# Folding the two halo matmuls of the local band into one, with combined edge tiles prepared by GpSimd during attention

A Trainium2 kernel in raw Bass, reviewed for correctness before it was run.

## The reference

~~~python
import numpy as np
import jax
import jax.numpy as jnp
def _softmax(x, axis=-1):
    return jax.nn.softmax(x, axis=axis)
def _gelu(x):
    return jax.nn.gelu(x, approximate=True)
def _silu(x):
    return jax.nn.silu(x)
def _sigmoid(x):
    return jax.nn.sigmoid(x)
def _layernorm(x, axis=-1, eps=1e-05):
    m = jnp.mean(x, axis=axis, keepdims=True)
    v = jnp.var(x, axis=axis, keepdims=True)
    return (x - m) / jnp.sqrt(v + eps)
def _scatter_add(tgt, idx, src, axis=0):
    return tgt.at[idx].add(src)
def _segment_sum(src, seg, n):
    return jax.ops.segment_sum(src, seg, n)
kernel_name = 'mk_seq_preln_d1_jaxref_r4_e9fa6a'
def setup_inputs(seed: int=0):
    np.random.seed(seed)
    _w = jnp.asarray
    def _L0_attn_setup():
        import jax, jax.numpy as jnp
        import numpy as np
        DIM = 256
        NUM_HEADS = 16
        HEAD_DIM = DIM // NUM_HEADS
        TAU = 1.0
        LAMBDA_JUMP = 0.6
        LAMBDA_LOCAL = 0.4
        MIN_ENTROPY = 0.5
        WINDOW = 3
        EPS = 1e-10
        def local_diffusion_kernel(seq_len, strength, window=WINDOW):
            i = jnp.arange(seq_len)
            d = i[:, None] - i[None, :]
            k = jnp.where(jnp.abs(d) <= window, jnp.exp(-d.astype(jnp.float32) ** 2 / (2.0 * strength ** 2)), 0.0)
            return k / (k.sum(axis=-1, keepdims=True) + EPS)
        key = jax.random.key(seed)
        ks = jax.random.split(key, 9)
        scale = 0.02
        x = jax.random.normal(ks[0], (2, 512, DIM), dtype=jnp.float32)
        Wq = jax.random.normal(ks[1], (DIM, DIM), dtype=jnp.float32) * scale
        bq = jax.random.normal(ks[2], (DIM,), dtype=jnp.float32) * scale
        Wk = jax.random.normal(ks[3], (DIM, DIM), dtype=jnp.float32) * scale
        bk = jax.random.normal(ks[4], (DIM,), dtype=jnp.float32) * scale
        Wv = jax.random.normal(ks[5], (DIM, DIM), dtype=jnp.float32) * scale
        bv = jax.random.normal(ks[6], (DIM,), dtype=jnp.float32) * scale
        Wo = jax.random.normal(ks[7], (DIM, DIM), dtype=jnp.float32) * scale
        bo = jax.random.normal(ks[8], (DIM,), dtype=jnp.float32) * scale
        return {'x': x, 'Wq': Wq, 'bq': bq, 'Wk': Wk, 'bk': bk, 'Wv': Wv, 'bv': bv, 'Wo': Wo, 'bo': bo}
    _L0_attn_in = _L0_attn_setup()
    def _L0_ffn_setup():
        import jax, jax.numpy as jnp
        import numpy as np
        key = jax.random.key(seed)
        ks = jax.random.split(key, 6)
        B, L, D, E = (4, 512, 256, 4)
        H = 4 * D
        x = jax.random.normal(ks[0], (B, L, D), dtype=jnp.float32)
        rW1 = jax.random.normal(ks[1], (D, 2 * D), dtype=jnp.float32) * (2.0 / D) ** 0.5
        rb1 = jnp.zeros((2 * D,), dtype=jnp.float32)
        rW2 = jax.random.normal(ks[2], (2 * D, E), dtype=jnp.float32) * (2.0 / (2 * D)) ** 0.5
        rb2 = jnp.zeros((E,), dtype=jnp.float32)
        We1 = jax.random.normal(ks[3], (E, D, H), dtype=jnp.float32) * (2.0 / D) ** 0.5
        be1 = jnp.zeros((E, H), dtype=jnp.float32)
        We2 = jax.random.normal(ks[4], (E, H, D), dtype=jnp.float32) * (2.0 / H) ** 0.5
        be2 = jnp.zeros((E, D), dtype=jnp.float32)
        return {'x': x, 'rW1': rW1, 'rb1': rb1, 'rW2': rW2, 'rb2': rb2, 'We1': We1, 'be1': be1, 'We2': We2, 'be2': be2}
    _L0_ffn_in = _L0_ffn_setup()
    _d = {'L0_attn_x': _L0_attn_in['x'], 'L0_attn_Wq': _L0_attn_in['Wq'], 'L0_attn_bq': _L0_attn_in['bq'], 'L0_attn_Wk': _L0_attn_in['Wk'], 'L0_attn_bk': _L0_attn_in['bk'], 'L0_attn_Wv': _L0_attn_in['Wv'], 'L0_attn_bv': _L0_attn_in['bv'], 'L0_attn_Wo': _L0_attn_in['Wo'], 'L0_attn_bo': _L0_attn_in['bo'], 'L0_ffn_rW1': _L0_ffn_in['rW1'], 'L0_ffn_rb1': _L0_ffn_in['rb1'], 'L0_ffn_rW2': _L0_ffn_in['rW2'], 'L0_ffn_rb2': _L0_ffn_in['rb2'], 'L0_ffn_We1': _L0_ffn_in['We1'], 'L0_ffn_be1': _L0_ffn_in['be1'], 'L0_ffn_We2': _L0_ffn_in['We2'], 'L0_ffn_be2': _L0_ffn_in['be2']}
    _x0 = _d['L0_attn_x']
    _d['L0_attn_x'] = jax.random.normal(jax.random.fold_in(jax.random.key(seed), 1), (2, 2048, 256), dtype=_x0.dtype)
    del _x0
    return _d
def reference(L0_attn_x, L0_attn_Wq, L0_attn_bq, L0_attn_Wk, L0_attn_bk, L0_attn_Wv, L0_attn_bv, L0_attn_Wo, L0_attn_bo, L0_ffn_rW1, L0_ffn_rb1, L0_ffn_rW2, L0_ffn_rb2, L0_ffn_We1, L0_ffn_be1, L0_ffn_We2, L0_ffn_be2):
    def _L0_attn_ref(x, Wq, bq, Wk, bk, Wv, bv, Wo, bo):
        import jax, jax.numpy as jnp
        import numpy as np
        DIM = 256
        NUM_HEADS = 16
        HEAD_DIM = DIM // NUM_HEADS
        TAU = 1.0
        LAMBDA_JUMP = 0.6
        LAMBDA_LOCAL = 0.4
        MIN_ENTROPY = 0.5
        WINDOW = 3
        EPS = 1e-10
        def local_diffusion_kernel(seq_len, strength, window=WINDOW):
            i = jnp.arange(seq_len)
            d = i[:, None] - i[None, :]
            k = jnp.where(jnp.abs(d) <= window, jnp.exp(-d.astype(jnp.float32) ** 2 / (2.0 * strength ** 2)), 0.0)
            return k / (k.sum(axis=-1, keepdims=True) + EPS)
        B, S, D = x.shape
        H, hd = (NUM_HEADS, HEAD_DIM)
        Q = (x @ Wq.T + bq).reshape(B, S, H, hd).transpose(0, 2, 1, 3)
        K = (x @ Wk.T + bk).reshape(B, S, H, hd).transpose(0, 2, 1, 3)
        V = (x @ Wv.T + bv).reshape(B, S, H, hd).transpose(0, 2, 1, 3)
        scores = jnp.einsum('bhqd,bhkd->bhqk', Q, K) / (TAU * np.sqrt(hd).astype(np.float32))
        A = jax.nn.softmax(scores, axis=-1)
        entropy = -jnp.sum(A * jnp.log(A + EPS), axis=-1, keepdims=True)
        stable = jax.lax.stop_gradient((entropy >= MIN_ENTROPY).astype(A.dtype))
        A = stable * A + (1.0 - stable) * jax.lax.stop_gradient(A)
        L = local_diffusion_kernel(S, LAMBDA_LOCAL)
        A_stable = LAMBDA_JUMP * A + (1.0 - LAMBDA_JUMP) * L[None, None, :, :]
        out = jnp.einsum('bhqk,bhkd->bhqd', A_stable, V)
        out = out.transpose(0, 2, 1, 3).reshape(B, S, D)
        return out @ Wo.T + bo
    def _L0_ffn_ref(x, rW1, rb1, rW2, rb2, We1, be1, We2, be2):
        import jax, jax.numpy as jnp
        import numpy as np
        E = We1.shape[0]
        top_k = min(2, E)
        rh = jax.nn.gelu(x @ rW1 + rb1, approximate=False)
        router_logits = rh @ rW2 + rb2
        router_probs = jax.nn.softmax(router_logits, axis=-1)
        expert_weights, expert_indices = jax.lax.top_k(router_probs, top_k)
        one_hot = jax.nn.one_hot(expert_indices, E, dtype=x.dtype)
        token_mask = one_hot.sum(axis=2)
        combine_w = (one_hot * expert_weights[..., None]).sum(axis=2)
        out = jnp.zeros_like(x)
        for e in range(E):
            xi = x * token_mask[..., e:e + 1]
            h = jax.nn.gelu(xi @ We1[e] + be1[e], approximate=False)
            yo = h @ We2[e] + be2[e]
            out = out + yo * combine_w[..., e:e + 1]
        return out
    x = L0_attn_x
    x = x + _L0_attn_ref(_layernorm(x, axis=-1), L0_attn_Wq, L0_attn_bq, L0_attn_Wk, L0_attn_bk, L0_attn_Wv, L0_attn_bv, L0_attn_Wo, L0_attn_bo)
    x = x + _L0_ffn_ref(_layernorm(x, axis=-1), L0_ffn_rW1, L0_ffn_rb1, L0_ffn_rW2, L0_ffn_rb2, L0_ffn_We1, L0_ffn_be1, L0_ffn_We2, L0_ffn_be2)
    return x
_drawn_inputs = setup_inputs
def setup_inputs(seed=0):
    import zlib
    import numpy as np
    out = dict(_drawn_inputs(seed))
    spreads = {'L0_ffn_rb1': (0.0, 0.1),
     'L0_ffn_rb2': (0.0, 0.1),
     'L0_ffn_be1': (0.0, 0.1),
     'L0_ffn_be2': (0.0, 0.1)}
    factors = {'L0_attn_Wq': 8.0,
     'L0_attn_bq': 22.08,
     'L0_attn_Wk': 8.0,
     'L0_attn_bk': 64.0,
     'L0_attn_bv': 2.794}
    for name, (base, spread) in spreads.items():
        noise = np.random.default_rng([zlib.crc32(name.encode()), seed]).standard_normal(out[name].shape)
        drawn = base * np.exp(spread * noise) if base else spread * noise
        out[name] = jnp.asarray(drawn.astype(out[name].dtype))
    for name, factor in factors.items():
        out[name] = (out[name] * factor).astype(out[name].dtype)
    return out
~~~

## The kernel before

This version passed the check below.

Parts that the change does not touch are left out, as marked.

~~~python
from contextlib import ExitStack
import numpy as np
import concourse.bass as bass
from concourse import mybir
F32 = mybir.dt.float32
F32R = mybir.dt.float32r
BF16 = mybir.dt.bfloat16
ALU = mybir.AluOpType
ACT = mybir.ActivationFunctionType
AXIS = mybir.AxisListType
I32 = mybir.dt.int32
U32 = mybir.dt.uint32
P = 128
BATCH, SEQ, DIM = 2, 2048, 256
HEADS = 16
HD = DIM // HEADS
TOKENS = BATCH * SEQ
TILES = TOKENS // P
BT = 4
BLOCK = BT * P
BLOCKS = TOKENS // BLOCK
BPS = SEQ // BLOCK
ST = SEQ // P
KD = DIM // P
NHEADS = BATCH * HEADS
EXPERTS, HIDDEN, RHID = 4, 1024, 512
MH = HIDDEN // P
MR = RHID // P
JUMP, LOCAL_STRENGTH, WINDOW, EPS = 0.6, 0.4, 3, 1e-10
LN_EPS = 1e-5
PIECES = 2
Q_ROWS, K_ROWS = (0, 1, 0), (0, 0, 1)
STACK = HD * len(Q_ROWS)
SROWS = STACK + PIECES
ROW_TILES = 2
ROW_TILE = P // ROW_TILES
SPLIT = SEQ // ROW_TILES
STACK_ROWS = ROW_TILE + SROWS
STACK_DMAS = 2 * ROW_TILES * len(Q_ROWS)
WIN = P + 2 * WINDOW
BAND = BT * WIN + 2 * WINDOW
LOOK = 21
SHIFT_AT = 12
QUAD = 32
PER_TOKEN = 2
SLOTS = 512
ST_TILES = SLOTS // P
HALF_TILE = SLOTS // 2
REGION = TOKENS
XS_ROWS = EXPERTS * REGION + SLOTS
GATE_AT, ID_AT, ROW = DIM, DIM + EXPERTS, DIM + 8
CHUNK = 512
W_CHUNKS = 2 * DIM * HIDDEN // (P * CHUNK)
STEPS = TOKENS // HALF_TILE
HALF_TILES = PER_TOKEN * TOKENS // HALF_TILE + EXPERTS - 1
EARLY = PER_TOKEN * SEQ // SLOTS - EXPERTS + 1
SINGLES = EXPERTS + (HALF_TILES - EXPERTS) % 2
LATE = (HALF_TILES - SINGLES) // 2 - EARLY
PAIRS = EARLY + LATE
MOE_TILES = PAIRS + SINGLES
TILE_COL = list(range(EARLY))
# ... lines 62 to 64 left out
TILE_BT = [BT if col < PAIRS else BT // 2 for col in TILE_COL]
BT_UPTO = [sum(TILE_BT[:n]) for n in range(MOE_TILES + 1)]
def ds(start, size):
    return bass.ds(start, size)
def twice(engine, pairs, body):
    with engine.Fori(0, pairs - 1) as i:
        body(i, False)
    body(pairs - 1, True)
def wait_apart(engine, count, sem, value, held, held_value):
    if isinstance(value, int):
        engine.wait_ge(sem, value)
    else:
        engine.reg_mov(count, value)
        engine.wait_ge(held, held_value)
        engine.wait_ge(sem, count)
def load_stack(sp, dram, which, rows, stack, n, split, signal):
    for h in range(ROW_TILES):
        toks = slice(h * SPLIT, (h + 1) * SPLIT) if split else slice(0, SEQ)
        for j, c in enumerate(rows):
            row = h * ROW_TILE + j * HD
            sp.dma_start(stack[row:row + HD, :].bitcast(F32),
                         dram["qk_pieces"][which, ds(n, 1), :, c, toks].squeeze(0)).then_inc(signal, 16)
def load_max(sp, dram, q_stack, k_stack, n, signal):
    load_stack(sp, dram, 0, Q_ROWS, q_stack, n, False, signal)
    load_stack(sp, dram, 1, K_ROWS, k_stack, n, True, signal)
def load_score(sp, dram, q_stack, k_stack, n, signal):
    load_stack(sp, dram, 0, Q_ROWS, q_stack, n, True, signal)
    load_stack(sp, dram, 1, K_ROWS, k_stack, n, False, signal)
def mix_heads(nc, keep, out, i, m):
    b, kt = i // BPS, (i % BPS) * BT
    band, o, v = keep["band"], *(keep[n].rearrange("p b t h d -> p b t (h d)")[:, b, :, m * P:(m + 1) * P] for n in "ov")
    for t in range(BT):
        nc.tensor.matmul(out[:, t * P:(t + 1) * P], o[:, kt + t, :], keep["jump"][:], start=t == 0, stop=False)
    for t in range(BT):
        q0, q1 = max(0, t * P - WINDOW), min(BLOCK, (t + 1) * P + WINDOW)
        c0 = t * WIN + q0 - (t * P - WINDOW)
        nc.tensor.matmul(out[:, q0:q1], v[:, kt + 1 + t, :], band[:, c0:c0 + q1 - q0],
                         start=False, stop=False)
    for at, q0, c0 in ((kt, 0, BT * WIN), (kt + BT + 1, BLOCK - WINDOW, BT * WIN + WINDOW)):
        last = nc.tensor.matmul(out[:, q0:q0 + WINDOW], v[:, at, :], band[:, c0:c0 + WINDOW],
                                start=False, stop=q0 > 0)
    return last
def project(nc, ctx, dram, keep, block):
    def sb(name, shape, dt=F32):
        return ctx.enter_context(nc.sbuf_tensor(name, shape, dt))
    def sem(name):
        return ctx.enter_context(nc.semaphore(name))
    x_sb, v_sb, ident, max_q, max_k = (keep[n] for n in ("x", "v", "ident", "max_q0", "max_k0"))
    w = {"q": sb("w_q", [P, KD, DIM]), "k": sb("w_k", [P, KD, DIM]), "v": keep["w_v"]}
    bias_v, xnT = keep["bias_v"], keep["xnT"]
    bias_qk = sb("bias_qk", [P, 2, KD])
    half = sb("half", [P, BT])
    stats = [sb(f"stats{u}", [P, BT, 6]) for u in range(2)]
    mv = [sb(f"mv{u}", [P, BT, 2]) for u in range(2)]
    var = [sb(f"var{u}", [P, BT]) for u in range(2)]
    rstd = [sb(f"rstd{u}", [P, BT]) for u in range(2)]
    xn = [sb(f"xn{u}", [P, BT, DIM]) for u in range(2)]
    pieces = [sb(f"pieces{u}", [P, 2, KD, PIECES, BLOCK], F32R) for u in range(2)]
    psum = keep["psum"]
    ps_t = psum[:, 0:2, :]
    ps_qk = [psum[:, 4 + j, :] for j in range(2 * KD)]
    QK = 2 * KD
    ident_in, weights_in, pool_set = sem("ident_in"), sem("weights_in"), sem("pool_set")
    biases_in = keep["biases_in"]
    x_in = [sem(f"x_in{u}") for u in range(2)]
    stats_done, mv_done, var_ready, rstd_ready = sem("stats_done"), sem("mv_done"), sem("var_ready"), sem("rstd_ready")
# ... lines 131 to 134 left out
    def peeled(engine, body):
        body(0, True, False)
        with engine.Fori(1, pairs - 1) as i:
            body(i, False, False)
        body(pairs - 1, False, True)
    @block.sync
    def _(sp):
# ... lines 142 to 151 left out
        for dst, src in ((bias_qk[:, 0, :], dram["bq"]), (bias_qk[:, 1, :], dram["bk"]),
                         (bias_v[:], dram["bv"].rearrange("(o f) -> o f", o=1).partition_broadcast(P)),
                         (keep["jump"][:], dram["jump"])):
            sp.dma_start(dst, src).then_inc(biases_in, 16)
# ... lines 156 to 160 left out
        for seq in range(BATCH):
            with sp.Fori(seq * BPS // 2, (seq + 1) * BPS // 2) as i:
                for u in range(2):
                    n = 2 * i + u
                    for qk in range(2):
                        for m in range(KD):
                            sp.wait_ge(piece_lo, QK * n + 2 * qk + m + 1)
                            head = seq * HEADS + m * (HEADS // KD)
                            dst = dram["qk_pieces"][qk, head:head + HEADS // KD, :, :, ds((n % BPS) * BLOCK, BLOCK)]
                            sp.dma_start(dst.rearrange("h d c t -> (h d) c t"),
                                         pieces[u][:, qk, m, :, :].bitcast(F32)).then_inc(stored[u], 16)
            for u in range(2):
                sp.wait_ge(stored[u], 16 * QK * (seq + 1) * BPS // 2)
            if seq == 0:
                load_max(sp, dram, max_q, max_k, 0, first_stack)
    @block.gpsimd
    def _(pool):
        nc.gpsimd.memset(half[:], -0.5).then_inc(pool_set, 1)
        nc.gpsimd.memset(v_sb[:, :, 0], 0.0).then_inc(pool_set, 1)
        nc.gpsimd.memset(v_sb[:, :, ST + 1], 0.0).then_inc(pool_set, 1)
        pool.wait_ge(pool_set, 3)
        with pool.Fori(0, pairs) as i:
            for u in range(2):
                pool.wait_ge(var_ready, 2 * i + u + 1)
                nc.gpsimd.tensor_tensor(rstd[u][:], var[u][:], half[:], ALU.pow).then_inc(rstd_ready, 1)
    @block.vector
    def _(dve):
# ... lines 188 to 281 left out
def attend(nc, ctx, dram, keep, block):
    def sb(name, shape, dt=F32):
        return ctx.enter_context(nc.sbuf_tensor(name, shape, dt))
    def sem(name):
        return ctx.enter_context(nc.semaphore(name))
# ... lines 287 to 309 left out
    CH = BPS
    CHUNKS = (0, 2, 1, 3)
    RING = 3
    UNITS = CH * ST + 2
    HEADS_AT = 1
    def unit(n, kb, c, ends=False):
        after = (kb > HEADS_AT + 1) + (kb > SHIFT_AT + 1 and not ends)
        return n * UNITS, CH * kb + c + after
    def heads_unit(n):
        return n * UNITS, CH * (HEADS_AT + 2)
    def shift_unit(n):
        return n * UNITS, CH * (SHIFT_AT + 2) + 1
    def count_of(at):
        return at[0] + at[1] + 1
    def bank_of(at):
        return ps_s[at[1] % RING]
    SHIFT_DMAS = PIECES * ROW_TILES
    PARTS = 2
# ... lines 328 to 332 left out
    QK = 2 * KD
# ... lines 334 to 349 left out
    PV_OPEN = 2
    SCORE_ONES = 2 * ROW_TILES
    POOL_SET = SCORE_ONES + 2
    VB = 2
    BANKS = VB * BLOCKS
    SHIFT_HALF = 2 * (ST + 1)
    FIRST_SCORES = 2 * LOOK - CH
    V_AHEAD = 2
    def v_tiles_before(half):
        spread = V_AHEAD + half * (TILES - 2 - V_AHEAD) // (FIRST_SCORES - 1)
        return spread if half < FIRST_SCORES else min(TILES, TILES - 2 + half - FIRST_SCORES)
    BANKS_BEFORE_SHIFT = v_tiles_before(SHIFT_HALF) // 2
    ps_v = [ps_s[r % VB] for r in range(BANKS - 1)] + [ps_o]
    def v_tiles(b, vb):
        return v_sb[:, ds(b // BPS, 1), ds(1 + (b % BPS) * BT + 2 * vb, 2), :, :].squeeze(1)
    @block.sync
    def _(sp):
# ... lines 367 to 383 left out
        load_shift(0)
        sp.dma_start(keep["band"][:], dram["band"][0]).then_inc(keep["band_in"], 16)
        def load_chunk(n):
            sp.dma_start(w_raw[:], dram["we"][ds(n, 1)].squeeze(0)).then_inc(w_in, 16)
# ... lines 388 to 392 left out
        pad_slots(NHEADS)
        sp.dma_start(dram["out"][TOKENS:, :], dram["pads"][:, 0:DIM]).then_inc(pads_in, 16)
        load_chunk(0)
        def body(i, last):
# ... lines 397 to 411 left out
        twice(sp, pairs, body)
    @block.gpsimd
    def _(pool):
        for u in range(2):
            pool.wait_ge(stored[u], 16 * QK * BLOCKS // 2)
        pool.wait_ge(biases_in, 16 * 5)
        for u in range(2):
            for h in range(ROW_TILES):
                row = h * ROW_TILE
                nc.gpsimd.memset(score_k[u][row + QUAD:row + SROWS, :].bitcast(F32), 1.0).then_inc(ones_set, 1)
                pool.wait_ge(ones_set, ROW_TILES * u + h + 1)
        for u in range(2):
            nc.gpsimd.memset(v_ones[u][:], 1.0).then_inc(ones_set, 1)
            pool.wait_ge(ones_set, SCORE_ONES + u + 1)
        nc.gpsimd.memset(heads_sb[:], 1.0).then_inc(o_copied, 1)
        pool.wait_ge(o_copied, 1)
        def stage(n, u):
            nc.gpsimd.tensor_copy(v_ones[u][:, :, 0:HD], v_sb[:, n // HEADS, 1:ST + 1, n % HEADS, :]
                                  ).then_inc(v_in, 1)
        def add_bias(b):
            for vb in range(VB):
                pool.wait_ge(v_copied, VB * b + vb + 1)
                nc.gpsimd.tensor_tensor(v_tiles(b, vb), v_tiles(b, vb),
                                        bias_v[:].rearrange("p (o h d) -> p o h d", o=1, d=HD)
                                        .broadcast_to([P, 2, HEADS, HD]), ALU.add).then_inc(v_biased, 1)
        with pool.Fori(0, BPS) as b:
            add_bias(b)
        pool.wait_ge(v_biased, VB * BPS)
        stage(0, 0)
        pool.wait_ge(v_in, 1)
        stage(1, 1)
        with pool.Fori(BPS, BLOCKS) as b:
            add_bias(b)
        pool.wait_ge(v_biased, VB * BLOCKS)
        pool.wait_ge(route_in, 16 * 5)
        nc.gpsimd.tensor_copy(w_r1_hi[:], w_r1[:]).then_inc(route_split, 1)
        pool.wait_ge(route_split, 1)
        nc.gpsimd.tensor_tensor(w_r1_lo[:], w_r1[:], w_r1_hi[:].bitcast(F32), ALU.subtract).then_inc(route_split, 1)
        pool.wait_ge(route_split, 2)
        nc.gpsimd.tensor_tensor(x_sb[:], x_sb[:], bias_o[:].unsqueeze(1).broadcast_to([P, TILES, DIM]),
                                ALU.add).then_inc(route_split, 1)
        pool.wait_ge(route_split, 3)
        def split_shift(m):
            pool.wait_ge(shift_step, m + 1)
            if m == 1:
                pool.wait_ge(first_tr, 1)
            elif m > 1:
                pool.wait_ge(s_ready, count_of(shift_unit(m - 2)))
            nc.gpsimd.tensor_copy(shift[:, 0, :], neg_max[:]).then_inc(shift_hi, 1)
            pool.wait_ge(shift_hi, m + 1)
            nc.gpsimd.tensor_tensor(shift[:, 1, :], neg_max[:], shift[:, 0, :].bitcast(F32), ALU.subtract
                                    ).then_inc(shift_ready, 1)
        def normalise(n):
            tok = heads_tok[:].rearrange("p (c b e) -> p c b e", c=BT, b=BPS)
            inv = inv_sum[:].rearrange("p (c b) -> p c b", c=BT)
            pool.wait_ge(inv_ready, n + 1)
            out = o_sb[:, (n - 1) // HEADS, :, (n - 1) % HEADS, :] if n > 0 else keep["spare"]
            out = out.rearrange("p (b c) d -> p c b d", c=BT)
            nc.gpsimd.tensor_tensor(out, tok[:, :, :, 0:HD], inv.unsqueeze(3).broadcast_to([P, BT, BPS, HD]),
                                    ALU.mult).then_inc(tok_used, 1)
        def split_chunk(n):
            pool.wait_ge(w_in, 16 * (n + 1))
            pool.wait_ge(w_stored, 16 * (n + 1))
            nc.gpsimd.tensor_copy(w_pair[:, 0, :], w_raw[:]).then_inc(w_hi, 1)
            pool.wait_ge(w_hi, n + 1)
            nc.gpsimd.tensor_tensor(w_pair[:, 1, :], w_raw[:], w_pair[:, 0, :].bitcast(F32), ALU.subtract
                                    ).then_inc(w_lo, 1)
        pool.sem_inc(w_stored, 16)
        for n in range(NHEADS):
            split_chunk(n)
            normalise(n)
            if n + 1 < NHEADS:
                split_shift(n + 1)
            if n + 2 < NHEADS:
                pool.wait_ge(pv_done, ST * (n + 1) + PV_OPEN)
                pool.wait_ge(v_in, n + 2)
                stage(n + 2, n % 2)
        normalise(NHEADS)
    @block.vector
    def _(dve):
        def maxima(g, t):
            for p in range(2):
                dve.wait_ge(m_ready, 2 * g + p + 1)
                nc.vector.tensor_reduce(part_max[:, t, p:p + 1], ps_m[p].rearrange("q b f -> q (b f)"),
                                        axis=AXIS.X, op=ALU.max).then_inc(m_read, 1)
        def split_shift(m):
            dve.wait_ge(m_read, 2 * ST * (m + 1))
            if not isinstance(m, int) or m > 0:
                dve.wait_ge(shift_ready, m)
            nc.vector.tensor_reduce(neg_max[:], part_max[:], axis=AXIS.X, op=ALU.max, negate=True
                                    ).then_inc(shift_step, 1)
            dve.wait_ge(shift_step, m + 1)
        def invert(n):
            tok = heads_tok[:].rearrange("p (c b e) -> p c b e", c=BT, b=BPS)
            inv = inv_sum[:].rearrange("p (c b) -> p c b", c=BT)
            dve.wait_ge(exp_done, count_of(heads_unit(n)))
            nc.vector.reciprocal(inv, tok[:, :, :, HD]).then_inc(inv_ready, 1)
        for t in range(ST):
            maxima(t, t)
        split_shift(0)
        dve.wait_ge(shift_step, 1)
        nc.vector.tensor_copy(shift[:, 0, :], neg_max[:]).then_inc(shift_hi, 1)
# ... lines 514 to 530 left out
        dve.wait_ge(last_copied, 1)
        tok = heads_tok[:].rearrange("p (c b e) -> p c b e", c=BT, b=BPS)
        nc.vector.reciprocal(inv_sum[:].rearrange("p (c b) -> p c b", c=BT), tok[:, :, :, HD]).then_inc(inv_ready, 1)
    @block.scalar
    def _(act):
        act.sem_inc(pv_done, PV_OPEN)
        def exp(n, kb, c, ends):
            at, chunk = unit(n, kb, c, ends), CHUNKS[c]
            if c == 0:
                act.wait_ge(pv_done, ST * n + kb - 1 + PV_OPEN)
            act.wait_ge(s_ready, count_of(at))
            nc.scalar.activation(probs[kb % 2][:, chunk * BLOCK:(chunk + 1) * BLOCK], bank_of(at), ACT.Exp,
                                 scale=float(HD) ** -0.5).then_inc(exp_done, 1)
        def copy_shift(at):
            act.wait_ge(s_ready, count_of(at))
            nc.scalar.activation(shift_row[:], bank_of(at)[0:PIECES * ST, 0:P], ACT.Copy).then_inc(exp_done, 1)
        def copy_tok(n):
            if not isinstance(n, int) or n > 0:
# ... lines 549 to 554 left out
        def copy_v(b, vb, bank):
            act.wait_ge(v_ready, VB * b + vb + 1)
            nc.scalar.activation(v_tiles(b, vb), bank.rearrange("p (t h d) -> p t h d", t=2, d=HD), ACT.Copy
                                 ).then_inc(v_copied, 1)
        with act.Fori(0, BANKS_BEFORE_SHIFT // VB) as b:
# ... lines 560 to 566 left out
        for c in range(CH):
            exp(0, 0, c, False)
            if c == 1:
                copy_v((BANKS - 1) // VB, (BANKS - 1) % VB, ps_o)
        def body(i, last):
            for u in range(2):
                n = 2 * i + u
                ends = last and u == 1
                for kb in range(ST):
                    nxt = (n, kb + 1) if kb < ST - 1 else (n + 1, 0)
                    more = not (ends and kb == ST - 1)
                    for c in range(CH):
                        if more:
                            exp(*nxt, c, ends)
                    if kb == ST - 1:
                        copy_o(n)
# ... lines 583 to 592 left out
    def _(pe):
        count = pe.alloc_register("attend_count")
        def maxima(g, t, u, p):
# ... lines 596 to 601 left out
            last.then_inc(m_ready, 1)
        def wait_bank(at):
            if not isinstance(at[0], int) or at[0] + at[1] >= RING:
                pe.wait_ge(exp_done, at[0] + at[1] - RING + 1)
        def scores(n, kb, u, c, ends):
            at = unit(n, kb, c, ends)
            wait_bank(at)
            h, part = CHUNKS[c] // ROW_TILES, CHUNKS[c] % ROW_TILES
            rows = slice(h * ROW_TILE, h * ROW_TILE + SROWS)
            nc.tensor.matmul(bank_of(at), score_k[u][rows, kb * P:(kb + 1) * P],
                             score_q[u][rows, part * BLOCK:(part + 1) * BLOCK], start=True, stop=True
                             ).then_inc(s_ready, 1)
        def values(n, kb, u, part, ends):
            if part == 0:
                pe.wait_ge(exp_done, count_of(unit(n, kb, CH - 1, ends)))
                if kb == 0:
                    pe.wait_ge(o_copied, n + 1)
            at = part * BLOCK // PARTS
            for j in range(BPS):
                last = nc.tensor.matmul(ps_o[QUAD * j:QUAD * (j + 1), at:at + BLOCK // PARTS], v_ones[u][:, kb, :],
                                        probs[kb % 2][:, j * BLOCK + at:j * BLOCK + at + BLOCK // PARTS],
                                        start=kb == 0 and part == 0, stop=kb == ST - 1 and part == PARTS - 1)
            if part == PARTS - 1:
                last.then_inc(pv_done, 1)
        def transpose_shift(out):
            return nc.tensor.transpose(out, shift[:].rearrange("p c t -> p (c t)").bitcast(F32), ident[:])
        def transpose_heads(out):
            for c in range(BT):
                last = nc.tensor.transpose(out[:, c * P:(c + 1) * P], heads_sb[:, c * P:(c + 1) * P], ident[:])
            return last
        def project_v(r, t):
            b, vb = r // VB, r % VB
# ... lines 634 to 636 left out
            for k in range(KD):
                last = nc.tensor.matmul(ps_v[r][:, t * DIM:(t + 1) * DIM], xnT[:, b, k, toks], w_v[:, k, :],
                                        start=k == 0, stop=k == KD - 1)
            if t == 1:
# ... lines 641 to 647 left out
        for t in range(LOOK):
# ... lines 649 to 651 left out
            for p in range(2):
# ... lines 653 to 661 left out
                if half >= FIRST_SCORES:
                    scores(0, 0, 0, half - FIRST_SCORES, False)
                for vt in range(v_tiles_before(half), v_tiles_before(half + 1)):
                    project_v(vt // 2, vt % 2)
        pe.wait_ge(v_copied, BANKS)
        def body(i, last):
            for u in range(2):
                n = 2 * i + u
                ends = last and u == 1
                pe.wait_ge(v_in, n + 1)
                for kb in range(ST):
# ... lines 673 to 682 left out
                    if more_scores:
                        scores(*nxt, 0, ends)
                    if more_maxima:
                        maxima(g, ahead % ST, mu, 0)
                    if more_scores:
                        scores(*nxt, 1, ends)
                    values(n, kb, u, 0, ends)
                    if more_scores:
                        scores(*nxt, 2, ends)
                    if more_maxima:
                        maxima(g, ahead % ST, mu, 1)
                    if more_scores:
                        scores(*nxt, 3, ends)
                    values(n, kb, u, 1, ends)
                    if kb == HEADS_AT:
                        wait_bank(heads_unit(n))
                        pe.wait_ge(o_copied, n + 1)
                        transpose_heads(bank_of(heads_unit(n))).then_inc(s_ready, 1)
                    if kb == SHIFT_AT and not ends:
                        wait_bank(shift_unit(n))
                        wait_apart(pe, count, shift_ready, n + 2, ones_set, POOL_SET)
                        transpose_shift(bank_of(shift_unit(n))[0:PIECES * ST, 0:P]).then_inc(s_ready, 1)
        twice(pe, pairs, body)
        pe.wait_ge(keep["band_in"], 16)
        pe.wait_ge(m_read, 2 * ST * NHEADS)
        pe.wait_ge(tok_used, HEADS)
        mix_heads(nc, keep, psum[:, 4, :], 0, 0).then_inc(keep["a_ready"][0], 1)
        pe.wait_ge(o_copied, NHEADS + 1)
        transpose_heads(ps_tr).then_inc(last_tr, 1)
        mix_heads(nc, keep, psum[:, 5, :], 0, 1).then_inc(keep["a_ready"][1], 1)
def route_and_experts(nc, ctx, dram, keep, block):
    def sb(name, shape, dt=F32):
        return ctx.enter_context(nc.sbuf_tensor(name, shape, dt))
    def sem(name):
        return ctx.enter_context(nc.semaphore(name))
    x_sb, v_sb, o_sb, ident, jump = (keep[n] for n in ("x", "v", "o", "ident", "jump"))
    w_o, w_r1_hi, w_r1_lo, w_r2, b_r1 = (keep[n] for n in ("w_o", "w_r1_hi", "w_r1_lo", "w_r2", "b_r1"))
    chosen, table = keep["chosen"], keep["table"]
    XROWS = 4
    band = keep["band"]
    half = sb("half_route", [P, BT])
    attnT = sb("attnT", [P, KD, BLOCK])
    stats = sb("stats_route", [P, BT, 6])
    mv = sb("mv_route", [P, BT, 2])
    var = sb("var_route", [P, BT])
    rstd = sb("rstd_route", [P, BT])
    xrow = [sb(f"xrow{u}", [P, BT, ROW]) for u in range(XROWS)]
    xT_hi, xT_lo = (sb(n, [P, KD, BLOCK], F32R) for n in ("route_xT_hi", "route_xT_lo"))
    rh = sb("rh", [P, MR, BLOCK])
    logitsT = sb("logitsT", [P, BLOCK])
    b_r2 = sb("b_r2", [P, EXPERTS])
    before = sb("before", [P, 2, EXPERTS, EXPERTS])
# ... lines 735 to 772 left out
    CELLS = BT * EXPERTS
# ... lines 774 to 785 left out
    CONSTS, SETS = 5, 1 + XROWS
    SCATTERS = PER_TOKEN * BT
    HALF = BLOCKS // BATCH
# ... lines 789 to 791 left out
    LAG, PS_H, H, HALVES = 2, 2, 2, 4
    TURN = 4
    w = keep["w"]
    x_at = x_sb[:].rearrange("p t f -> p (t f)")
    ends = np.cumsum([0, BT * ROW, BT * ROW, SLOTS, SLOTS, MH + DIM, MH + DIM])
    xs0, xs1, h0, h1, biases0, biases1 = (x_at[:, int(a):int(b)] for a, b in zip(ends, ends[1:]))
    xs = [part.rearrange("p (t f) -> p t f", f=ROW) for part in (xs0, xs1)]
    h, biases = [h0, h1], [biases0, biases1]
    y = [x_sb[:, HALF * BT:HALF * BT + BT, :], attnT[:].rearrange("p k (a f) -> p (k a) f", f=DIM)]
    h_hi = [sb(f"h_hi{c}", [P, SLOTS], F32R)[:] for c in range(HALVES)]
    h_lo = [sb(f"h_lo{c}", [P, SLOTS], F32R)[:] for c in range(HALVES)]
# ... lines 803 to 806 left out
    TOKEN_SETS = 3
# ... lines 808 to 825 left out
    ROUNDS = HALF // 2
    LAST_LOGITS, LAST_GATES, LAST_SLOTS, LATE_TABLE = 0, 1, 3, 4
    @block.sync
    def _(sp):
        def all_partitions(name, pattern):
            return dram[name].rearrange(pattern, o=1).partition_broadcast(P)
        def load_band(i):
            sp.wait_ge(a_ready[KD - 1], i)
            sp.dma_start(band[:], dram["band"][i % BPS]).then_inc(band_in, 16)
        def store_residual(i):
            sp.wait_ge(residual, i + 1)
# ... lines 837 to 894 left out
    def _(pool):
        nc.gpsimd.memset(half[:], -0.5).then_inc(half_set, 1)
        for u in range(XROWS):
            nc.gpsimd.memset(xrow[u][:, :, ID_AT:ROW], 0.0).then_inc(half_set, 1)
        pool.wait_ge(half_set, SETS)
        def invert(i):
            pool.wait_ge(var_ready, i + 1)
            nc.gpsimd.tensor_tensor(rstd[:], var[:], half[:], ALU.pow).then_inc(rstd_ready, 1)
        def scatter(i):
            if i == 0:
# ... lines 905 to 1219 left out
    def _(pe):
# ... lines 1221 to 1289 left out
        def tile_transposes(i):
# ... lines 1291 to 1296 left out
            for k in range(KD):
                for t in range(TILE_BT[i]):
                    last = nc.tensor.transpose(ps_x[:, k, t * P:(t + 1) * P], xs[u][:, t, k * P:(k + 1) * P], ident[:])
            last.then_inc(x_tr, 1)
        def hidden(i, m):
# ... lines 1302 to 1307 left out
            hi, lo = xT[u]
            at, n = (m % 4) * P, TILE_BT[i] * P
            terms = [(c, xx, k) for c, xx in ((0, hi), (0, lo), (1, hi)) for k in range(KD)]
            for j, (c, xx, k) in enumerate(terms):
                last = nc.tensor.matmul(ps_h[m % PS_H][:, 0:n], w[u][:, 2 * k + m // 4, c, at:at + P], xx[:, k, 0:n],
                                        start=j == 0, stop=j == len(terms) - 1)
            last.then_inc(h_ready, 1)
        def output(i, m):
# ... lines 1316 to 1324 left out
            pe.wait_ge(h_lo_ready, s + 1)
            chunk, at = W1 + m // 2, (m % 2) * DIM
            for t in range(TILE_BT[i]):
                toks = slice(t * P, (t + 1) * P)
                for j, (hs, c) in enumerate(((h_hi, 0), (h_hi, 1), (h_lo, 0))):
                    last = nc.tensor.matmul(ps_y[u][:, t // 2, (t % 2) * DIM:(t % 2 + 1) * DIM],
                                            hs[m % HALVES][:, toks], w[u][:, chunk, c, at:at + DIM],
                                            start=m == 0 and j == 0 and t % 2 == 0,
                                            stop=m == MH - 1 and j == 2 and t % 2 == 1)
# ... lines 1334 to 1367 left out
def program(nc, dram):
    with ExitStack() as whole:
        def sb(name, shape, dt=F32):
            return whole.enter_context(nc.sbuf_tensor(name, shape, dt))
        def sem(name):
            return whole.enter_context(nc.semaphore(name))
        keep = {
            "x": sb("x_sb", [P, TILES, DIM]), "ident": sb("ident_sb", [P, P]), "jump": sb("jump_sb", [P, P]),
            "chosen": sb("chosen", [P, MOE_TILES, EXPERTS]), "table": sb("table", [P, 2, MOE_TILES], I32),
            "w_stored": sem("w_stored"), "pads_in": sem("pads_in"),
            "psum": whole.enter_context(nc.psum_tensor("psum", [P, 8, BLOCK], F32)),
        }
        dram["qk_pieces"] = nc.dram_tensor("qk_pieces", (2, NHEADS, HD, PIECES, SEQ), F32, kind="Internal").ap()
        dram["w_split"] = nc.dram_tensor("w_split", (EXPERTS * W_CHUNKS, P, 2, CHUNK), F32, kind="Internal").ap()
        dram["xs"] = nc.dram_tensor("xs", (XS_ROWS, ROW), F32, kind="Internal").ap()
        with ExitStack() as tokens:
            def token_sb(name, shape, dt=F32):
                return tokens.enter_context(nc.sbuf_tensor(name, shape, dt))
            keep["band"] = token_sb("band", [P, BAND])
            keep["band_in"], keep["a_ready"] = sem("band_in"), [sem(f"a_ready{m}") for m in range(KD)]
            keep["w_o"] = token_sb("w_o", [P, KD, DIM])
            for n in ("w_r1_hi", "w_r1_lo"):
                keep[n] = token_sb(n, [P, KD, RHID], F32R)
            keep["w_r2"] = token_sb("w_r2", [P, MR, QUAD])
            keep["b_r1"] = token_sb("b_r1", [P, MR])
            with ExitStack() as heads:
                def head_sb(name, shape, dt=F32):
                    return heads.enter_context(nc.sbuf_tensor(name, shape, dt))
                keep["v"] = head_sb("v_sb", [P, BATCH, ST + 2, HEADS, HD])[:]
                keep["o"] = head_sb("o_sb", [P, BATCH, ST, HEADS, HD])[:]
                keep["spare"] = head_sb("spare", [P, ST, HD])[:]
                for n, toks in (("max_q0", SEQ), ("max_k0", SPLIT)):
                    keep[n] = head_sb(n, [STACK_ROWS, toks], F32R)
                keep["w_v"] = head_sb("w_v", [P, KD, DIM])
                keep["bias_v"] = head_sb("bias_v", [P, DIM])
                keep["xnT"] = keep["o"].rearrange("p s (b k t) h d -> p (s b) k (t h d)", b=BPS, k=KD)
                for n, shape, dt in (("part_max", [P, ST, 2], F32), ("neg_max", [P, ST], F32),
                                     ("shift", [P, PIECES, ST], F32R), ("shift_row", [PIECES * ST, P], F32R)):
                    keep[n] = head_sb(n, shape, dt)
                for n in ("biases_in", "xnT_ready", "piece_lo", "first_stack"):
                    keep[n] = sem(n)
                keep["stored"] = [sem(f"stored{u}") for u in range(2)]
                with nc.Block() as block:
                    for stage in (project, attend):
                        with ExitStack() as ctx:
                            stage(nc, ctx, dram, keep, block)
            keep["w"] = [token_sb(f"w{u}", [P, W_CHUNKS, 2, CHUNK], F32R) for u in range(2)]
            keep["w_end"] = token_sb("w_end", [P, NHEADS * (ST + 2) * HD + (NHEADS + 1) * ST * HD - 4 * W_CHUNKS * CHUNK], F32R)
            with nc.Block() as block, ExitStack() as ctx:
                route_and_experts(nc, ctx, dram, keep, block)
def local_band():
    q, t = np.arange(SEQ)[:, None], np.arange(SEQ)[None, :]
    d = (q - t).astype(np.float32)
    k = np.where(np.abs(d) <= WINDOW, np.exp(-d ** 2 / np.float32(2.0 * LOCAL_STRENGTH ** 2)), np.float32(0))
    k = k / (k.sum(-1, keepdims=True, dtype=np.float32) + np.float32(EPS))
    k = (np.float32(1.0 - JUMP) * k).astype(np.float32)
    padded = np.zeros((SEQ + 2 * P, SEQ + 2 * P), np.float32)
    padded[P:-P, P:-P] = k
    band = np.zeros((BPS, P, BAND), np.float32)
    for j in range(BPS):
        start = P + j * BLOCK
        for t in range(BT):
            key = start + t * P
            band[j, :, t * WIN:(t + 1) * WIN] = padded[key - WINDOW:key + P + WINDOW, key:key + P].T
        halo = band[j, :, BT * WIN:]
        halo[96:, 0:WINDOW] = padded[start:start + WINDOW, start - P:start].T[96:]
        end = start + BLOCK
        halo[:96, WINDOW:] = padded[end - WINDOW:end, end:end + P].T[:96]
    return band
def kernel(**inputs):
    import concourse.bacc as bacc
# ... lines 1439 to 1445 left out
    we1 = f["We1"].reshape(EXPERTS, KD, P, HIDDEN // CHUNK, CHUNK).transpose(0, 1, 3, 2, 4)
    we2 = f["We2"].reshape(EXPERTS, MH * DIM // CHUNK, CHUNK // DIM, P, DIM).transpose(0, 1, 3, 2, 4)
    we = np.concatenate([we1.reshape(EXPERTS, -1, P, CHUNK), we2.reshape(EXPERTS, -1, P, CHUNK)], axis=1)
    be = np.zeros((EXPERTS, P, MH + DIM), np.float32)
    be[:, :, :MH] = f["be1"].reshape(EXPERTS, MH, P).transpose(0, 2, 1)
    be[:, :, MH:] = f["be2"][:, None, :]
# ... lines 1452 to 1457 left out
    def columns(v):
        return v.reshape(-1, P).T
    arrays = {
        "x": a["x"].reshape(TOKENS, DIM),
        "wqT": a["Wq"].T, "wkT": a["Wk"].T, "wvT": a["Wv"].T, "woT": a["Wo"].T,
        "bq": columns(a["bq"]), "bk": columns(a["bk"]), "bv": a["bv"], "bo": a["bo"],
# ... lines 1464 to 1466 left out
        "counting": np.stack([p < t, p < P + t], axis=1).astype(np.float32),
        "ident": eye, "jump": np.float32(JUMP) * eye, "band": local_band(),
        "before": np.stack([j > e, j < e]).astype(np.float32),
    }
    nc = bacc.Bacc("TRN2", target_bir_lowering=False, num_devices=1)
    arrays = {n: np.ascontiguousarray(v) for n, v in arrays.items()}
    dram = {n: nc.dram_tensor(f"in_{n}", v.shape, mybir.dt.from_np(v.dtype), kind="ExternalInput").ap()
            for n, v in arrays.items()}
    dram["out"] = nc.dram_tensor("out", (TOKENS + SLOTS, DIM), F32, kind="ExternalOutput").ap()
    program(nc, dram)
    r = run_bass_kernel_spmd(nc, [{f"in_{n}": v for n, v in arrays.items()}], core_ids=[0])
    return r.results[0]["out"][:TOKENS].reshape(BATCH, SEQ, DIM)
~~~

## The change

Each 512-token block needs a few keys from the tile before it and the tile after it for the windowed diffusion term. This change packs both neighbours into one 128-row tile per block: rows 96 to 127 come from the previous tile and rows 0 to 95 from the next. A single matmul with a two-run output access pattern then replaces two tiny ones. GpSimd builds the eight edge tiles during the first eight heads, using `w_v` and `bias_v` once they are dead and a new five-tile buffer for the rest.

~~~diff
--- before.py
+++ after.py
@@ -99,12 +99,11 @@
         q0, q1 = max(0, t * P - WINDOW), min(BLOCK, (t + 1) * P + WINDOW)
         c0 = t * WIN + q0 - (t * P - WINDOW)
         nc.tensor.matmul(out[:, q0:q1], v[:, kt + 1 + t, :], band[:, c0:c0 + q1 - q0],
                          start=False, stop=False)
-    for at, q0, c0 in ((kt, 0, BT * WIN), (kt + BT + 1, BLOCK - WINDOW, BT * WIN + WINDOW)):
-        last = nc.tensor.matmul(out[:, q0:q0 + WINDOW], v[:, at, :], band[:, c0:c0 + WINDOW],
-                                start=False, stop=q0 > 0)
-    return last
+    ends = bass.AP(out.tensor, out.offset, [out.ap[0], [BLOCK - WINDOW, 2], [1, WINDOW]])
+    return nc.tensor.matmul(ends, keep["edge"][i][:, m * P:(m + 1) * P],
+                            band[:, BT * WIN:].rearrange("p (e w) -> p e w", e=2), start=False, stop=True)
 def project(nc, ctx, dram, keep, block):
     def sb(name, shape, dt=F32):
         return ctx.enter_context(nc.sbuf_tensor(name, shape, dt))
     def sem(name):
@@ -442,8 +441,12 @@
         stage(1, 1)
         with pool.Fori(BPS, BLOCKS) as b:
             add_bias(b)
         pool.wait_ge(v_biased, VB * BLOCKS)
+        def edge(b):
+            kt, rows = (b % BPS) * BT, keep["edge"][b].rearrange("p (h d) -> p h d", d=HD)
+            nc.gpsimd.tensor_copy(rows[96:], v_sb[96:, b // BPS, kt]).then_inc(keep["edge_made"], 1)
+            nc.gpsimd.tensor_copy(rows[:96], v_sb[:96, b // BPS, kt + BT + 1]).then_inc(keep["edge_made"], 1)
         pool.wait_ge(route_in, 16 * 5)
         nc.gpsimd.tensor_copy(w_r1_hi[:], w_r1[:]).then_inc(route_split, 1)
         pool.wait_ge(route_split, 1)
         nc.gpsimd.tensor_tensor(w_r1_lo[:], w_r1[:], w_r1_hi[:].bitcast(F32), ALU.subtract).then_inc(route_split, 1)
@@ -485,8 +488,10 @@
             if n + 2 < NHEADS:
                 pool.wait_ge(pv_done, ST * (n + 1) + PV_OPEN)
                 pool.wait_ge(v_in, n + 2)
                 stage(n + 2, n % 2)
+            if n < BLOCKS:
+                edge(n)
         normalise(NHEADS)
     @block.vector
     def _(dve):
         def maxima(g, t):
@@ -705,8 +710,9 @@
         twice(pe, pairs, body)
         pe.wait_ge(keep["band_in"], 16)
         pe.wait_ge(m_read, 2 * ST * NHEADS)
         pe.wait_ge(tok_used, HEADS)
+        pe.wait_ge(keep["edge_made"], 2 * BLOCKS)
         mix_heads(nc, keep, psum[:, 4, :], 0, 0).then_inc(keep["a_ready"][0], 1)
         pe.wait_ge(o_copied, NHEADS + 1)
         transpose_heads(ps_tr).then_inc(last_tr, 1)
         mix_heads(nc, keep, psum[:, 5, :], 0, 1).then_inc(keep["a_ready"][1], 1)
@@ -1389,8 +1395,9 @@
             for n in ("w_r1_hi", "w_r1_lo"):
                 keep[n] = token_sb(n, [P, KD, RHID], F32R)
             keep["w_r2"] = token_sb("w_r2", [P, MR, QUAD])
             keep["b_r1"] = token_sb("b_r1", [P, MR])
+            keep["edge_made"] = sem("edge_made")
             with ExitStack() as heads:
                 def head_sb(name, shape, dt=F32):
                     return heads.enter_context(nc.sbuf_tensor(name, shape, dt))
                 keep["v"] = head_sb("v_sb", [P, BATCH, ST + 2, HEADS, HD])[:]
@@ -1399,8 +1406,11 @@
                 for n, toks in (("max_q0", SEQ), ("max_k0", SPLIT)):
                     keep[n] = head_sb(n, [STACK_ROWS, toks], F32R)
                 keep["w_v"] = head_sb("w_v", [P, KD, DIM])
                 keep["bias_v"] = head_sb("bias_v", [P, DIM])
+                edge = head_sb("edge", [P, BLOCKS - KD - 1, DIM])
+                keep["edge"] = ([keep["w_v"][:, k, :] for k in range(KD)] + [keep["bias_v"][:]]
+                                + [edge[:, b, :] for b in range(BLOCKS - KD - 1)])
                 keep["xnT"] = keep["o"].rearrange("p s (b k t) h d -> p (s b) k (t h d)", b=BPS, k=KD)
                 for n, shape, dt in (("part_max", [P, ST, 2], F32), ("neg_max", [P, ST], F32),
                                      ("shift", [P, PIECES, ST], F32R), ("shift_row", [PIECES * ST, P], F32R)):
                     keep[n] = head_sb(n, shape, dt)
~~~

## The check

The check is the build for the chip, then a run in the instruction-level simulator with its race detector on. The run must end, and the outputs must be finite and agree with the reference within bounds. The ways it can end:

A. it passes
B. a data race: two accesses to the same memory (SBUF, PSUM or DRAM) that nothing orders, a PSUM bank conflict among them
C. a semaphore race: a wait that different increments can meet, or an increment or clear that is not ordered with a wait and can change what the wait sees
D. deadlock or hang: instructions wait on each other for ever, whether the build finds the cycle, the simulator stops, or the run times out
E. NaN or inf turns up in an output or on the way
F. wrong values: finite, but they differ from the reference by more than the check allows
G. a read of memory that was never written or still holds another tile's data, or an access out of bounds
H. the build refuses the kernel: no space, an operand or instruction that the hardware rules do not allow, or a check of the builder such as low-precision accumulation
I. the chip stops the program with an error

## The review, before the run

**Algebra of the merged matmul: safe.** `local_band` fills only `halo[96:, 0:WINDOW]` and `halo[:96, WINDOW:]`, and the other halo rows are zero. With edge rows 96 and up from tile `kt`, and rows below 96 from tile `kt + BT + 1`, columns 0..2 and 509..511 receive the same sums as before. The output pattern `[BLOCK - WINDOW, 2], [1, WINDOW]` stays inside one 2 KiB bank. Those columns were already written in this group, so `start=False` accumulates.

**Operand rules: no objection found.** The copies start at partitions 96 and 0, both sides are F32, and the shapes are `[32, 16, 16]` and `[96, 16, 16]`. `mix_heads` already indexes with plain Python integers, so `keep["edge"][i]` resolves.

**Writers and readers inside `attend`: safe.**
- `edge(0)` and `edge(1)` overwrite `w_v`. They follow `pool.wait_ge(pv_done, ST * (n + 1) + PV_OPEN)`, and PE reaches those increments only after every `project_v`.
- `edge(2)` overwrites `bias_v`. All bias adds finished at `pool.wait_ge(v_biased, VB * BLOCKS)`, which also completes the `v` data being copied.
- The zero halo tiles are covered by `pool_set`.
- Count: 8 blocks give 16 increments, and PE waits for `2 * BLOCKS` = 16. Nothing on the path to those increments depends on that final PE wait, so no deadlock appears.

**Lifetime after `attend`: least trust.** `attend` runs `mix_heads` only for block 0. `load_band(i)` and `a_ready` in `route_and_experts` show the other blocks being mixed there. By then the `heads` stack has closed.

`v`, `o` and `spare` survive that close because `w0`, `w1` and `w_end` are laid over them: 2·8192 + 1280 = 17664 words, exactly 9216 + 8192 + 256. `w_end` was not enlarged, so the routing tensors begin where `max_q0` began.

Bytes per partition from that point, before any small alignment padding:
- Old layout: `max_q0` 0–8192, `max_k0` –12288, `w_v` –14336, `bias_v` –15360, `edge` –20480.
- New layout: `half_route`, `attnT`, `stats_route`, `mv_route`, `var_route` and `rstd_route` take 4272. Each `xrow` takes 4·264·4 = 4224.
- So `xrow1` is 8496–12720, `xrow2` is 12720–16944 and `xrow3` is 16944–21168.

All the edge tiles therefore lie under `xrow1` to `xrow3`. Edge 1 (13312–14336) lies inside `xrow2`. Edges 5 to 7 lie inside `xrow3`.

GpSimd opens the routing block with `nc.gpsimd.memset(xrow[u][:, :, ID_AT:ROW], 0.0)`. For `xrow2`, t = 0, that writes bytes 13760–13776, which are columns 112..115 of edge 1. PE reads those columns as weights for block 1, m = 0. The visible gates for that mix are the band load and earlier PE work, and the change adds no wait against `half_set`.

The same conflict repeats when normalised rows fill `xrow2` for block 2 while PE may be mixing block 3 from edge 3. `edge_made` orders only the creation of the tiles, not this reuse.

If hidden waits happen to order all of these, the data is still lost. Block 3 fills `xrow3`, and blocks 5 to 7 later take edge tiles from it. On a chip the result would be finite but wrong in a few boundary tokens. The distance-1 weight is about 0.016, so normalised values would do modest harm. Token ids stored as floats would do much more.

**Other risks.** The extra 5 KiB might not fit beside `attend`'s hidden buffers, though the reuse of `w_v` and `bias_v` suggests the space was counted. All edge bytes are written before use, so a never-written read is unlikely.

The most likely first report is an unordered access between PE's edge read and a write to `xrow`.

Chances: A 5%, B 70%, C 1%, D 1%, E 1%, F 17%, G 2%, H 3%, I 0%.

Forecast: B

## The result

The version failed with a data race.

~~~text
RaceCondition: Serialization hazard (Pool instruction with Q7 core 6 reading SBUF partitions 96-111 then Pool instruction with Q7 core 0 reading SBUF partitions 96-111): the earlier instruction is Pool instruction #53 and engine Pool is only synchronized with Pool instructions through #52 when the current instruction issues; two Q7 cores both reading, or both writing, the same 16 SBUF partitions at the same time can corrupt data and hang the Pool engine (seen on trn2 hardware). Make the Pool engine wait for the earlier instruction's completion before it issues the current one.
Earlier instruction:
I-1273 :  PL TensorCopy wait:S[v_in]>=2 out=[dt.float32@v_ones0_set:[[512, 128], [32, 16], [1, 16]]] in=[dt.float32@v_sb_set+288:[[9216, 128], [256, 16], [1, 16]]]  update:S[v_in]++1
Current instruction:
I-1274 :  PL TensorCopy out=[dt.float32@w_v_set+49152:[[512, 32], [1, 256]]] in=[dt.float32@v_sb_set+884736:[[9216, 32], [1, 256]]]  update:S[edge_made]++1
~~~

## The repair

A later version passed the same check. Against the failing version:

~~~diff
--- before.py
+++ after.py
@@ -439,19 +439,21 @@
         stage(0, 0)
         pool.wait_ge(v_in, 1)
         stage(1, 1)
         with pool.Fori(BPS, BLOCKS) as b:
             add_bias(b)
         pool.wait_ge(v_biased, VB * BLOCKS)
         def edge(b):
             kt, rows = (b % BPS) * BT, keep["edge"][b].rearrange("p (h d) -> p h d", d=HD)
             nc.gpsimd.tensor_copy(rows[96:], v_sb[96:, b // BPS, kt]).then_inc(keep["edge_made"], 1)
+            pool.wait_ge(keep["edge_made"], 2 * b + 1)
             nc.gpsimd.tensor_copy(rows[:96], v_sb[:96, b // BPS, kt + BT + 1]).then_inc(keep["edge_made"], 1)
+            pool.wait_ge(keep["edge_made"], 2 * b + 2)
         pool.wait_ge(route_in, 16 * 5)
         nc.gpsimd.tensor_copy(w_r1_hi[:], w_r1[:]).then_inc(route_split, 1)
         pool.wait_ge(route_split, 1)
         nc.gpsimd.tensor_tensor(w_r1_lo[:], w_r1[:], w_r1_hi[:].bitcast(F32), ALU.subtract).then_inc(route_split, 1)
         pool.wait_ge(route_split, 2)
         nc.gpsimd.tensor_tensor(x_sb[:], x_sb[:], bias_o[:].unsqueeze(1).broadcast_to([P, TILES, DIM]),
                                 ALU.add).then_inc(route_split, 1)
         pool.wait_ge(route_split, 3)
         def split_shift(m):
@@ -484,18 +486,19 @@
             split_chunk(n)
             normalise(n)
             if n + 1 < NHEADS:
                 split_shift(n + 1)
             if n + 2 < NHEADS:
                 pool.wait_ge(pv_done, ST * (n + 1) + PV_OPEN)
                 pool.wait_ge(v_in, n + 2)
                 stage(n + 2, n % 2)
             if n < BLOCKS:
+                pool.wait_ge(v_in, n + 3)
                 edge(n)
         normalise(NHEADS)
     @block.vector
     def _(dve):
         def maxima(g, t):
             for p in range(2):
                 dve.wait_ge(m_ready, 2 * g + p + 1)
                 nc.vector.tensor_reduce(part_max[:, t, p:p + 1], ps_m[p].rearrange("q b f -> q (b f)"),
                                         axis=AXIS.X, op=ALU.max).then_inc(m_read, 1)
@@ -1396,39 +1399,39 @@
                 keep[n] = token_sb(n, [P, KD, RHID], F32R)
             keep["w_r2"] = token_sb("w_r2", [P, MR, QUAD])
             keep["b_r1"] = token_sb("b_r1", [P, MR])
             keep["edge_made"] = sem("edge_made")
             with ExitStack() as heads:
                 def head_sb(name, shape, dt=F32):
                     return heads.enter_context(nc.sbuf_tensor(name, shape, dt))
                 keep["v"] = head_sb("v_sb", [P, BATCH, ST + 2, HEADS, HD])[:]
                 keep["o"] = head_sb("o_sb", [P, BATCH, ST, HEADS, HD])[:]
-                keep["spare"] = head_sb("spare", [P, ST, HD])[:]
-                for n, toks in (("max_q0", SEQ), ("max_k0", SPLIT)):
-                    keep[n] = head_sb(n, [STACK_ROWS, toks], F32R)
                 keep["w_v"] = head_sb("w_v", [P, KD, DIM])
                 keep["bias_v"] = head_sb("bias_v", [P, DIM])
                 edge = head_sb("edge", [P, BLOCKS - KD - 1, DIM])
                 keep["edge"] = ([keep["w_v"][:, k, :] for k in range(KD)] + [keep["bias_v"][:]]
                                 + [edge[:, b, :] for b in range(BLOCKS - KD - 1)])
+                keep["spare"] = head_sb("spare", [P, ST, HD])[:]
+                for n, toks in (("max_q0", SEQ), ("max_k0", SPLIT)):
+                    keep[n] = head_sb(n, [STACK_ROWS, toks], F32R)
                 keep["xnT"] = keep["o"].rearrange("p s (b k t) h d -> p (s b) k (t h d)", b=BPS, k=KD)
                 for n, shape, dt in (("part_max", [P, ST, 2], F32), ("neg_max", [P, ST], F32),
                                      ("shift", [P, PIECES, ST], F32R), ("shift_row", [PIECES * ST, P], F32R)):
                     keep[n] = head_sb(n, shape, dt)
                 for n in ("biases_in", "xnT_ready", "piece_lo", "first_stack"):
                     keep[n] = sem(n)
                 keep["stored"] = [sem(f"stored{u}") for u in range(2)]
                 with nc.Block() as block:
                     for stage in (project, attend):
                         with ExitStack() as ctx:
                             stage(nc, ctx, dram, keep, block)
             keep["w"] = [token_sb(f"w{u}", [P, W_CHUNKS, 2, CHUNK], F32R) for u in range(2)]
-            keep["w_end"] = token_sb("w_end", [P, NHEADS * (ST + 2) * HD + (NHEADS + 1) * ST * HD - 4 * W_CHUNKS * CHUNK], F32R)
+            keep["w_end"] = token_sb("w_end", [P, NHEADS * (ST + 2) * HD + (NHEADS + 1) * ST * HD + BLOCKS * DIM - 4 * W_CHUNKS * CHUNK], F32R)
             with nc.Block() as block, ExitStack() as ctx:
                 route_and_experts(nc, ctx, dram, keep, block)
 def local_band():
     q, t = np.arange(SEQ)[:, None], np.arange(SEQ)[None, :]
     d = (q - t).astype(np.float32)
     k = np.where(np.abs(d) <= WINDOW, np.exp(-d ** 2 / np.float32(2.0 * LOCAL_STRENGTH ** 2)), np.float32(0))
     k = k / (k.sum(-1, keepdims=True, dtype=np.float32) + np.float32(EPS))
     k = (np.float32(1.0 - JUMP) * k).astype(np.float32)
     padded = np.zeros((SEQ + 2 * P, SEQ + 2 * P), np.float32)
~~~

## Which parts matter

Each of these was run through the same check:

- only the part of the repair at lines 1413 to 1413 (from `keep["xnT"] = keep["o"].rearrange("p s (b k t) h d -> p (s b) k (t h d`) of the failing version: was refused by the build ("ValueError: Tensor name 'spare' already used (TensorDebugInfo(tensor_name='spare', format='NHC', shape=VecI64([128, 16, 16]))) /   line 1489, in kernel: program(nc, dram) /   line 1413, in program: keep["spare"] = head_sb("spare", [P, ST, HD])[:]")
- the repair without its part at lines 1405 to 1407 (from `keep["spare"] = head_sb("spare", [P, ST, HD])[:]`) of the failing version: was refused by the build ("ValueError: Tensor name 'spare' already used (TensorDebugInfo(tensor_name='spare', format='NHC', shape=VecI64([128, 16, 16]))) /   line 1492, in kernel: program(nc, dram) /   line 1416, in program: keep["spare"] = head_sb("spare", [P, ST, HD])[:]")
- the repair without its part at lines 1425 to 1425 (from `keep["w_end"] = token_sb("w_end", [P, NHEADS * (ST + 2) * HD + (NHEADS`) of the failing version: failed with a data race ("RaceCondition: Single-core race (core 0) / READ(w_v) without proper synchronization with prior op WRITE(half_route) which is Pool instruction #253, but this READ is only synchronized with Pool instructions through #252. / Prior Instruction I-6514 :  PL Memset out=[dt.float32@half_route_set:[[4, 128], [1, 4]]] mode=Const constant=3204448256  update:S[half_set]++1")
- only the part of the repair at lines 448 to 449 (from `nc.gpsimd.tensor_copy(rows[:96], v_sb[:96, b // BPS, kt + BT + 1]).the`) of the failing version: failed with a data race, as before
- only the part of the repair at lines 493 to 493 (from `edge(n)`) of the failing version: failed with a data race, as before
- only the part of the repair at lines 1425 to 1425 (from `keep["w_end"] = token_sb("w_end", [P, NHEADS * (ST + 2) * HD + (NHEADS`) of the failing version: failed with a data race, as before

## Why

**The fault.** Two GpSimd copies that follow each other give the same 16 partitions to different Q7 cores, and nothing makes the second wait for the first.

The two instructions can be counted out:
- I-1273 waits on `v_in` at 2 and reads `v_sb` at element 288, which is 256 + 2·16, so tile 1 and head 2. That is `stage(n + 2, n % 2)` at n = 0. It covers all 128 partitions.
- I-1274 reads `v_sb` at 884736 = 96·9216 and writes `w_v` at 49152 = 96·512. That is `nc.gpsimd.tensor_copy(rows[96:], v_sb[96:, b // BPS, kt])` in `edge(0)`. It covers 32 partitions from 96.

The message assigns partitions 96–111 to core 6 in the first and to core 0 in the second. So the detector counts cores from the instruction's own start partition. Between `stage(n + 2, n % 2)` and `edge(n)` the change puts no wait. Pool instruction #53 may still be running, and Pool is synchronised only through #52.

The same arithmetic applies on the way out. The next Pool instruction after `edge(0)` is the full-height copy in `split_chunk(1)`, whose core 6 reads 96–111. Its waits on `w_in` and `w_stored` say nothing about the edge copies.

**The repair of this fault.** `pool.wait_ge(v_in, n + 3)` holds `edge(n)` until the stage copy is complete. `stage(n + 2)` makes increment n + 3 of `v_in`, and it runs for all of n = 0..7. The `edge_made` waits hold later Pool work until the edge copies are done. These are real orderings, not a silenced check.

Neither half alone made the failing version pass. The edge waits alone failed with a data race, and so did the `v_in` wait alone. The messages of those two runs are not printed; the pairs above explain them by inference, and both runs also kept the failing layout. The two edge copies touch disjoint partitions, so one wait at `2 * b + 2` after both may suffice (not run).

**A second fault behind it.** The edge tiles must outlive `attend`, because `route_and_experts` mixes the later blocks. The failing version's `w_end` ends after `spare`, while the edge tiles lie beyond `max_k0`, under the routing buffers.

The repair moves the edge tiles ahead of `spare` and adds `BLOCKS * DIM` words to `w_end`. The protected span becomes 9216 + 8192 + 2048 + 256 = 19712 words: `v`, `o`, the edge tiles and `spare`.

The run without the larger `w_end` shows that this part is needed in the repaired layout. Protection then ends at word 17664, and `v` and `o` end at 17408. So `half_route` lands on `w_v[:, 1, :]`, which is `keep["edge"][1]`. The tool reports READ(`w_v`) against WRITE(`half_route`).

The larger `w_end` without the move would protect only 2048 words after `spare`, which is exactly `max_q0`. By this arithmetic the move is needed too. The two runs that split the move were refused because `spare` was declared twice, or its name reused, and they show nothing more. The run of the `w_end` part alone still failed with a data race; the first fault was still present in it.

**Not settled.** No run combines the Pool waits with the failing layout, so the race between the edge tiles and `xrow` in that layout is arithmetic only (not run). Whether each of the two `edge_made` waits is needed on its own is also not run.

## On a chip

The tool message says that two Q7 cores both reading the same 16 partitions can corrupt data and hang the Pool engine, and that this was seen on trn2 hardware, so harm on a chip is possible. The Trainium skill's "GPSIMD Engine Reference" supports the missing order: a core starts the next Pool instruction when its own share of the last is done, though the hazard it measures is a stale read after a write, not two reads.

## The review in hindsight

The letter was right, but the predicted pair was not the one reported. The review expected "an unordered access between PE's edge read and a write to `xrow`". The detector stopped earlier, inside `attend`, at the first edge copy.

The step that went wrong is "Writers and readers inside `attend`: safe". Order was checked only through data: who writes a buffer and who reads it. It was assumed that Pool instructions on the one queue needed no order among themselves when no data passes between them. The operand step was right that the copies are legal; the partition start of 96 that it noted was not followed up.

The code gave a hint. The other visible Pool instructions that start away from partition 0 are the `score_k` memsets, and each is followed at once by `pool.wait_ge(ones_set, ROW_TILES * u + h + 1)`. The visible Pool copies that run without such a wait cover the full height. `edge` had neither property.

The lifetime analysis was sound work. It found that `w_end` had not been enlarged, and the run without that part of the repair shows, in the repaired layout, that an edge tile outside the protected span races with a routing buffer. By the arithmetic it was a second fault, hidden behind the first.

## What to carry to other kernels

When a GpSimd instruction starts at a partition other than the one its neighbours start at, work out which Q7 core gets which 16 partitions in each. When a buffer gains a reader in a later phase, recompute the allocation that protects it after its scope closes, both its size and what lies in front of it. After one race is fixed, look for the next, since the message printed here names one pair.
